# A change to a kernel

A Trainium2 kernel in raw Bass. Each change is traced through the code before it is run; then its result is given, and at the end why.

## The inputs

From the reference program:

~~~python
kernel_name = 'mk_dlrm_tower_d1_rec_r8_a3cba7'
~~~

The reference program's inputs, by name, type and shape:

~~~text
dense_ctx: float32 [2048, 16]
ids: int32 [2048, 32]
tbl_0: float32 [1000, 64]
tbl_1: float32 [12500, 64]
tbl_2: float32 [125000, 64]
tbl_3: float32 [1250, 64]
tbl_4: float32 [12500, 64]
tbl_5: float32 [1250, 64]
tbl_6: float32 [1250, 64]
tbl_7: float32 [1000, 64]
tbl_8: float32 [1000, 64]
tbl_9: float32 [1250, 64]
tbl_10: float32 [12500, 64]
tbl_11: float32 [1250, 64]
tbl_12: float32 [125000, 64]
tbl_13: float32 [1000, 64]
tbl_14: float32 [125000, 64]
tbl_15: float32 [1000, 64]
tbl_16: float32 [1250, 64]
tbl_17: float32 [1250, 64]
tbl_18: float32 [1000, 64]
tbl_19: float32 [1000, 64]
tbl_20: float32 [1000, 64]
tbl_21: float32 [1250, 64]
tbl_22: float32 [1250, 64]
tbl_23: float32 [12500, 64]
tbl_24: float32 [1000, 64]
tbl_25: float32 [1250, 64]
tbl_26: float32 [1000, 64]
tbl_27: float32 [1000, 64]
tbl_28: float32 [12500, 64]
tbl_29: float32 [12500, 64]
tbl_30: float32 [1000, 64]
tbl_31: float32 [1250, 64]
W_top1: float32 [512, 512]
b_top1: float32 [512]
W_top2: float32 [512, 256]
b_top2: float32 [256]
W_top3: float32 [256, 1]
~~~

## The kernel

This version passes the check below.

~~~python
from contextlib import ExitStack
import concourse.bass as bass
import numpy as np
from concourse import mybir
P = 128
BATCH, FIELDS, DIM = 2048, 32, 64
VOCAB = [1000, 12500, 125000, 1250, 12500, 1250, 1250, 1000, 1000, 1250, 12500, 1250, 125000, 1000, 125000, 1000,
         1250, 1250, 1000, 1000, 1000, 1250, 1250, 12500, 1000, 1250, 1000, 1000, 12500, 12500, 1000, 1250]
GATHERED = [f for v in (125000, 12500) for f in range(FIELDS) if VOCAB[f] == v]
SMALL = [f for v in (1250, 1000) for f in range(FIELDS) if VOCAB[f] == v]
NG = len(GATHERED)
SCANNED = GATHERED[-1]
SCAN_ROWS = VOCAB[SCANNED] // 125
FIRST_SCANNED = 2
DENSE = 16
PAIRS = [(i, j) for i in range(FIELDS - 1) for j in range(i + 1, FIELDS)]
H1, H2 = 512, 256
CHUNKS = BATCH // P
TILE_CHUNKS = 2
TB = TILE_CHUNKS * P
TILES = BATCH // TB
TURNS = TILES // 2
PACKS, STRIPS = 6, 4
SLOTS = PACKS * STRIPS
STRIP = P // STRIPS
BLOCKS = 125
ROWS = [10, 10, 8, 8]
RMAX = max(ROWS)
PARTS = 3
TABLE = []
for vocab in (1250, 1000):
    own = [f for f in SMALL if VOCAB[f] == vocab]
    TABLE += own + [None] * (SLOTS // 2 - len(own))
PAIRS_OF_PACKS = PACKS // 2
NUMBERS = SLOTS * BATCH // P
HALF = SLOTS // 2 * TB
PLACE = {f: n for n, f in enumerate(GATHERED + SMALL)}
SUMROWS = PARTS * FIELDS
KT = H1 // P
NT2 = H2 // P
PAIR_ROWS_LAST = len(PAIRS) - (KT - 1) * P
GATHERS = NG * TILE_CHUNKS
GROUPS = 3
PER_GROUP = GATHERS // GROUPS
LATER_GATHERS = GATHERS - TILE_CHUNKS
LATER_LAST = PER_GROUP - TILE_CHUNKS
BROADCASTS = STRIPS + STRIPS
SCAN_CHUNKS = 4
SCAN_PIECES = [(0, 112), (112, 13)]
ROUND = 12582912.0
BF16_ONE = np.uint16(0x3F80)
def constants():
    sum_rows = np.zeros((P, PACKS, SUMROWS))
    row_in_block = np.full(P, -1.0)
    for g in range(STRIPS):
        for part in range(PARTS):
            for r in range(ROWS[g]):
                p = g * STRIP + part * RMAX + r
                row_in_block[p] = r
                for q in range(PACKS):
                    if TABLE[g * PACKS + q] is not None:
                        sum_rows[p, q, part * FIELDS + PLACE[TABLE[g * PACKS + q]]] = 1
    pair = np.zeros((P, KT, 2, P))
    for n, ij in enumerate(PAIRS):
        for side in range(2):
            for part in range(PARTS):
                pair[part * FIELDS + PLACE[ij[side]], n // P, side, n % P] = 1
    scan = np.zeros((P, PARTS, SUMROWS))
    for part in range(PARTS):
        scan[:SCAN_ROWS, part, part * FIELDS + PLACE[SCANNED]] = 1
    ones = np.concatenate([scan.reshape(P, -1), sum_rows.reshape(P, -1), pair.reshape(P, -1), np.eye(P)], axis=1)
    rows = np.repeat([ROWS[0], ROWS[-1]], P // 2)
    counters = np.stack([np.arange(P), row_in_block, 1.0 / rows, -rows], axis=1).astype(np.float32)
    return ones.astype(np.uint16) * BF16_ONE, counters
def dlrm_tower(nc, ids_rows, ids_slots, ids_scan, dense_t, small_tables, tables, W1, b1, W2, b2, W3, ones, counters, out):
    fp32, bf16, i32 = mybir.dt.float32, mybir.dt.bfloat16, mybir.dt.int32
    small = mybir.dt.uint8
    ALU, ACT, AX = mybir.AluOpType, mybir.ActivationFunctionType, mybir.AxisListType
    ctx = ExitStack()
    with ctx:
        def sb(name, shape, dt):
            return ctx.enter_context(nc.sbuf_tensor(name, shape, dt))
        def pb(name):
            return ctx.enter_context(nc.psum_tensor(name, [P, 512], fp32))
        def sem(name):
            return ctx.enter_context(nc.semaphore(name))
        ones_sb = sb("ones_sb", list(ones.shape), bf16)
        ends = np.cumsum([PARTS * SUMROWS, PACKS * SUMROWS, KT * 2 * P, P]).tolist()
        sel_scan = ones_sb[0:SCAN_ROWS, 0:ends[0]].rearrange("p (k m) -> p k m", k=PARTS)
        sel_rows = ones_sb[:, ends[0]:ends[1]].rearrange("p (q m) -> p q m", q=PACKS)
        sel_pair = ones_sb[0:SUMROWS, ends[1]:ends[2]].rearrange("p (k s m) -> p k s m", k=KT, s=2)
        ident = ones_sb[:, ends[2]:ends[3]]
        count_sb = sb("count_sb", [P, 4], fp32)
        block_of_p, row_of_p, inverse_of_p, minus_rows_of_p = [count_sb[:, n:n + 1] for n in range(4)]
        W1_sb = sb("W1_sb", [P, KT, H1], fp32)
        W2_sb = sb("W2_sb", [P, KT, H2], fp32)
        W3_sb = sb("W3_sb", [P, NT2], fp32)
        b1_sb = sb("b1_sb", [P, KT], fp32)
        b2_sb = sb("b2_sb", [P, NT2], fp32)
        rows = sb("rows", [P, PACKS, sum(ROWS) * DIM], fp32)
        sums = sb("sums", [P, SLOTS, RMAX], fp32)
        rest = sb("rest", [P, 2, SLOTS, RMAX], fp32)
        sum_parts = sb("sum_parts", [P, SLOTS, STRIP], bf16)
        number = sb("number", [P, NUMBERS], i32)
        scaled = sb("scaled", [P, NUMBERS], fp32)
        block = sb("block", [P, NUMBERS], fp32)
        block_small = sb("block_small", [P, NUMBERS], small)
        row_small = sb("row_small", [P, NUMBERS], small)
        scan_rows = rows[:, 0:3, :].rearrange("p q n -> p (q n)")[:, 0:SCAN_ROWS * DIM]
        scan_sums = sb("scan_sums", [P, SCAN_ROWS], fp32)
        scan_rest = sb("scan_rest", [P, 2, SCAN_ROWS], fp32)
        scan_parts = sb("scan_parts", [P, PARTS, SCAN_ROWS], bf16)
        scan_number = sb("scan_number", [P, CHUNKS], i32)
        scan_scaled = sb("scan_scaled", [P, CHUNKS], fp32)
        scan_block = sb("scan_block", [P, CHUNKS], fp32)
        scan_small = sb("scan_small", [P, 2, CHUNKS], small)
        scan_dram = nc.dram_tensor("scan_dram", [2, BATCH], small).ap()
        scan_all = sb("scan_all", [P, 2, BATCH], small)
        scan_onehot = sb("scan_onehot", [P, 2, TB], bf16)
        scan_picked = sb("scan_picked", [P, 2, PARTS, TB], bf16)
        blocks_dram = nc.dram_tensor("blocks_dram", [2, TILES, HALF], small).ap()
        row_dram = nc.dram_tensor("row_dram", [2, TILES, HALF], small).ap()
        index = sb("index", [P, CHUNKS, FIELDS], i32)
        block_all = sb("block_all", [P, 2, SLOTS * TB], small)
        row_all = sb("row_all", [P, 2, PACKS, TB], small)
        onehot = sb("onehot", [P, 2, SLOTS, TB], bf16)
        picked = sb("picked", [P, 2, PACKS, TB], bf16)
        gathered = sb("gathered", [P, 2, GATHERS, DIM], fp32)
        gsum = sb("gsum", [P, 2, NG, TILE_CHUNKS], fp32)
        grest = sb("grest", [P, 2, 2, NG, TILE_CHUNKS], fp32)
        gparts = sb("gparts", [P, 2, TILE_CHUNKS, PARTS, FIELDS], bf16)
        sums_t = sb("sums_t", [SUMROWS, 2, TB], bf16)
        right = sb("right", [P, 2, 2, TB], fp32)
        z = sb("z", [P, 2, KT, TB], fp32)
        h1 = sb("h1", [P, KT, TB], fp32)
        h2 = sb("h2", [P, NT2, TB], fp32)
        y_all = sb("y_all", [P, CHUNKS], fp32)
        ps_look = [pb("ps_look0"), pb("ps_look1")]
        ps_s = pb("ps_s")
        ps_left, ps_right = pb("ps_left"), pb("ps_right")
        ps_h1 = [pb("ps_h1a"), pb("ps_h1b")]
        ps_h2 = pb("ps_h2")
        ps_sum = ps_s[0:SUMROWS, 0:TB]
        ps_second = [ps_h2[:, 0:TB], ps_h1[0][:, 0:TB]]
        ps_y = ps_h1[1][:, 0:TILE_CHUNKS]
        ids_in = sem("ids_in")
        const_in = sem("const_in")
        count_in = sem("count_in")
        first_weights_in = sem("first_weights_in")
        weights_in = sem("weights_in")
        bias_in = sem("bias_in")
        table_in = [sem(f"table_in{s}") for s in range(SLOTS)]
        blocks_found = sem("blocks_found")
        blocks_stored = sem("blocks_stored")
        broadcast_in = [sem(f"broadcast_in{b}") for b in range(2)]
        index_in = sem("index_in")
        dense_in = [sem(f"dense_in{b}") for b in range(2)]
        gather_in = [[sem(f"gather_in{b}{g}") for g in range(GROUPS)] for b in range(2)]
        dve_step = sem("dve_step")
        tables_split = sem("tables_split")
        onehot_built = sem("onehot_built")
        looked_up = sem("looked_up")
        row_picked = sem("row_picked")
        gather_summed = sem("gather_summed")
        scan_table_in = [sem(f"scan_table_in{k}") for k in range(SCAN_CHUNKS)]
        scan_numbers_in = sem("scan_numbers_in")
        scan_split = sem("scan_split")
        scan_onehot_built = sem("scan_onehot_built")
        scan_looked_up = sem("scan_looked_up")
        scan_row_picked = sem("scan_row_picked")
        gather_split = sem("gather_split")
        sums_in_psum = sem("sums_in_psum")
        sums_copied = sem("sums_copied")
        pairs_in_psum = sem("pairs_in_psum")
        right_copied = sem("right_copied")
        z_ready = sem("z_ready")
        h1_in_psum = sem("h1_in_psum")
        h1_ready = sem("h1_ready")
        h2_in_psum = sem("h2_in_psum")
        h2_ready = sem("h2_ready")
        y_in_psum = sem("y_in_psum")
        y_free = sem("y_free")
        out_written = sem("out_written")
        def slots_of(q):
            return [s for s in range(q, SLOTS, PACKS) if TABLE[s] is not None]
        def columns(s):
            g = s // PACKS
            return slice(sum(ROWS[:g]) * DIM, sum(ROWS[:g + 1]) * DIM)
        def load_pack(eng, q):
            for s in slots_of(q):
                eng.dma_start(rows[:, q, columns(s)], small_tables[q, :, columns(s)]).then_inc(table_in[s], 16)
        bl = ctx.enter_context(nc.Block())
        @bl.sync
        def _(sp):
            W = PACKS * TB
            def load_tile(t, b):
                for g in range(STRIPS):
                    sp.dma_start(block_all[:, b, g * W:(g + 1) * W],
                                 blocks_dram[g // 2, bass.ds(t, 1), g % 2 * W:(g % 2 + 1) * W].broadcast_to([P, W])
                                 ).then_inc(broadcast_in[b], 16)
            def load_rows(t, b):
                for g in range(STRIPS):
                    sp.dma_start(row_all[g * STRIP:(g + 1) * STRIP, b, :, :].rearrange("p q n -> p (q n)"),
                                 row_dram[g // 2, bass.ds(t, 1), g % 2 * W:(g % 2 + 1) * W].broadcast_to([STRIP, W])
                                 ).then_inc(broadcast_in[b], 16)
            def load_dense(t, b):
                sp.dma_start(z[PAIR_ROWS_LAST:P, b, KT - 1, :], dense_t[bass.ds(t, 1), :, :].rearrange("o d n -> (o d) n")
                             ).then_inc(dense_in[b], 16)
            sp.dma_start(number[:, :], ids_slots).then_inc(ids_in, 16)
            sp.dma_start(scan_number[:, :], ids_scan).then_inc(ids_in, 16)
            sp.dma_start(count_sb[:, :], counters).then_inc(count_in, 16)
            sp.dma_start(index[:, :, :], ids_rows).then_inc(index_in, 16)
            load_pack(sp, 0)
            sp.wait_ge(blocks_found, 4)
            sp.dma_start(blocks_dram.rearrange("h t n -> (h t n)").rearrange("(p x) -> p x", p=P), block_small[:, :]
                         ).then_inc(blocks_stored, 16)
            sp.dma_start(row_dram.rearrange("h t n -> (h t n)").rearrange("(p x) -> p x", p=P), row_small[:, :]
                         ).then_inc(blocks_stored, 16)
            sp.dma_start(scan_dram.rearrange("s (p x) -> p s x", p=P),
                         scan_small[:, :, :]).then_inc(blocks_stored, 16)
            load_pack(sp, 1)
            sp.wait_ge(blocks_stored, 48)
            load_tile(0, 0)
            load_rows(0, 0)
            for q in range(2, PACKS):
                load_pack(sp, q)
            sp.dma_start(ones_sb[:, :], ones.bitcast(bf16)).then_inc(const_in, 16)
            load_dense(0, 0)
            for k in range(KT):
                sp.dma_start(W1_sb[:, k, :], W1[k * P:(k + 1) * P, :]).then_inc(first_weights_in, 16)
            load_tile(1, 1)
            load_rows(1, 1)
            sp.dma_start(scan_all[:, :, :], scan_dram.rearrange("(o s) n -> o s n", o=1).broadcast_to([P, 2, BATCH])
                         ).then_inc(scan_numbers_in, 16)
            load_dense(1, 1)
            sp.dma_start(b1_sb[:, :], b1).then_inc(bias_in, 16)
            sp.dma_start(b2_sb[:, :], b2).then_inc(bias_in, 16)
            sp.dma_start(W3_sb[:, :], W3).then_inc(weights_in, 16)
            sp.dma_start(W2_sb[:, :, :], W2.rearrange("(k p) n -> p k n", p=P)).then_inc(weights_in, 16)
            with sp.Fori(0, TURNS - 1) as turn:
                for b in range(2):
                    t = turn * 2 + b
                    sp.wait_ge(onehot_built, t + 1)
                    load_tile(t + 2, b)
                    sp.wait_ge(row_picked, t * PAIRS_OF_PACKS + PAIRS_OF_PACKS)
                    load_rows(t + 2, b)
                    sp.wait_ge(h1_in_psum, t * 2 + 2)
                    load_dense(t + 2, b)
            sp.wait_ge(y_free, TILES + 1)
            sp.dma_start(out, y_all[:, :]).then_inc(out_written, 16)
            sp.wait_ge(out_written, 16)
        @bl.gpsimd
        def _(pool):
            pool.wait_ge(index_in, 16)
            for t in range(TILES):
                b = t % 2
                for n in range(GATHERS if t < FIRST_SCANNED else LATER_GATHERS):
                    f, c = divmod(n, TILE_CHUNKS)
                    if t >= 2 and n % PER_GROUP == 0:
                        pool.wait_ge(gather_summed, (t - 2) * GROUPS + n // PER_GROUP + 1)
                    pool.indirect_dma_start(
                        gathered[:, b, n, :], None, tables[GATHERED[f]],
                        bass.IndirectOffsetOnAxis(index[:, t * TILE_CHUNKS + c, GATHERED[f]:GATHERED[f] + 1], 0)
                    ).then_inc(gather_in[b][n // PER_GROUP], 16)
        @bl.scalar
        def _(act):
            act.nop().then_inc(y_free, 1)
            def copy_sums(t, b):
                act.wait_ge(sums_in_psum, t + 1)
                act.activation(sums_t[:, b, :], ps_sum, ACT.Copy).then_inc(sums_copied, 1)
            def copy_right(t, half, ps):
                act.wait_ge(pairs_in_psum, t * 2 + half + 1)
                act.activation(right[:, half, :, :].rearrange("p k n -> p (k n)"), ps[:, :], ACT.Copy
                               ).then_inc(right_copied, 1)
            def second_units(t, k):
                act.wait_ge(h2_in_psum, t * NT2 + k + 1)
                act.activation(h2[:, k, :], ps_second[k], ACT.Relu, bias=b2_sb[:, k:k + 1]).then_inc(h2_ready, 1)
            def prepare_apart(t, b):
                copy_sums(t, b)
                copy_right(t, 0, ps_right)
                copy_right(t, 1, ps_h1[1])
            def tile(t, b, prepare):
                for k in range(KT):
                    if k % 2 == 0:
                        act.wait_ge(h1_in_psum, t * 2 + k // 2 + 1)
                    act.activation(h1[:, k, :], ps_h1[k // 2][:, k % 2 * TB:(k % 2 + 1) * TB], ACT.Relu,
                                   bias=b1_sb[:, k:k + 1]).then_inc(h1_ready, 1)
                    if prepare and k == 1:
                        copy_sums(t + 1, 1 - b)
                for k in range(NT2):
                    if prepare:
                        copy_right(t + 1, k, ps_right)
                    second_units(t, k)
                act.wait_ge(y_in_psum, t + 1)
                act.activation(y_all[:, bass.ds(t * TILE_CHUNKS, TILE_CHUNKS)], ps_y, ACT.Copy
                               ).then_inc(y_free, 1)
            prepare_apart(0, 0)
            w = SCAN_ROWS // SCAN_CHUNKS * DIM
            act.wait_ge(tables_split, 2)
            for k in range(SCAN_CHUNKS):
                for first, n in SCAN_PIECES:
                    act.dma_start(scan_rows[first:first + n, k * w:(k + 1) * w],
                                  tables[SCANNED].rearrange("(p r) d -> p (r d)", r=SCAN_ROWS)[
                                      first:first + n, k * w:(k + 1) * w]).then_inc(scan_table_in[k], 16)
            act.wait_ge(bias_in, 32)
            with act.Fori(0, TURNS - 1) as turn:
                for b in range(2):
                    tile(turn * 2 + b, b, True)
            tile(TILES - 2, 0, True)
            tile(TILES - 1, 1, False)
        @bl.vector
        def _(dve):
            steps = [0]
            SPLIT_STEPS = 4
            def step(instruction, base=0):
                steps[0] += 1
                instruction.then_inc(dve_step, 1)
                dve.wait_ge(dve_step, base + steps[0])
            def split(parts, value, left, base=0):
                step(dve.tensor_copy(parts[0], value), base)
                step(dve.tensor_tensor(left[0], value, parts[0], ALU.subtract), base)
                step(dve.tensor_copy(parts[1], left[0]), base)
                step(dve.tensor_tensor(left[1], left[0], parts[1], ALU.subtract), base)
                return dve.tensor_copy(parts[2], left[1])
            def build_onehot(t, b, arrivals, scan):
                dve.wait_ge(broadcast_in[b], arrivals)
                dve.tensor_scalar(onehot[:, b, :, :].rearrange("p s n -> p (s n)"), block_all[:, b, :],
                                  block_of_p, None, ALU.is_equal).then_inc(onehot_built, 1)
                if scan:
                    dve.wait_ge(scan_numbers_in, 16)
                    dve.tensor_scalar(scan_onehot[:, b, :], scan_all[:, 0, bass.ds(t * TB, TB)], block_of_p, None, ALU.is_equal
                                      ).then_inc(scan_onehot_built, 1)
            def pick_rows(t, b, i):
                dve.wait_ge(looked_up, t * PAIRS_OF_PACKS + i + 1)
                dve.scalar_tensor_tensor(
                    picked[:, b, 2 * i:2 * i + 2, :].rearrange("p q n -> p (q n)"),
                    row_all[:, b, 2 * i:2 * i + 2, :].rearrange("p q n -> p (q n)"),
                    row_of_p, ps_look[i % 2][:, :], ALU.is_equal, ALU.mult).then_inc(row_picked, 1)
            def pick_scan_rows(t, b):
                for i, parts in enumerate((slice(0, 2), slice(2, 3))):
                    dve.wait_ge(scan_looked_up, (t - FIRST_SCANNED) * 2 + i + 1)
                    k = parts.stop - parts.start
                    dve.scalar_tensor_tensor(
                        scan_picked[0:SCAN_ROWS, b, parts, :],
                        scan_all[0:SCAN_ROWS, 1:2, bass.ds(t * TB, TB)].broadcast_to([SCAN_ROWS, k, TB]), block_of_p[0:SCAN_ROWS, :],
                        ps_look[1 - i][0:SCAN_ROWS, 0:k * TB].rearrange("p (k n) -> p k n", k=k),
                        ALU.is_equal, ALU.mult).then_inc(scan_row_picked, 1)
            def sum_gathered(t, b, arrivals, last_gathers, base):
                for g in range(GROUPS):
                    dve.wait_ge(gather_in[b][g], arrivals[g])
                    first = g * PER_GROUP
                    n = slice(first, first + (PER_GROUP if g < GROUPS - 1 else last_gathers))
                    dve.tensor_reduce(gsum[:, b, :, :].rearrange("p f c -> p (f c)")[:, n],
                                      gathered[:, b, n, :], AX.X, ALU.add).then_inc(gather_summed, 1)
                dve.wait_ge(gather_summed, t * GROUPS + GROUPS)
                split([gparts[:, b, :, k, 0:NG].rearrange("p c f -> p f c") for k in range(PARTS)],
                      gsum[:, b, :, :], [grest[:, b, k, :, :] for k in range(2)], base).then_inc(gather_split, 1)
            def multiply_pairs(t, b, half, ps=ps_left):
                dve.wait_ge(right_copied, t * 2 + half + 1)
                if half == 0:
                    dve.tensor_tensor(z[:, b, 0:2, :].rearrange("p k n -> p (k n)"), ps[:, :],
                                      right[:, 0, :, :].rearrange("p k n -> p (k n)"), ALU.mult).then_inc(z_ready, 1)
                else:
                    dve.tensor_tensor(z[:, b, 2, :], ps[:, 0:TB], right[:, 1, 0, :], ALU.mult
                                      ).then_inc(z_ready, 1)
                    dve.tensor_tensor(z[0:PAIR_ROWS_LAST, b, 3, :], ps[0:PAIR_ROWS_LAST, TB:2 * TB],
                                      right[0:PAIR_ROWS_LAST, 1, 1, :], ALU.mult).then_inc(z_ready, 1)
            dve.wait_ge(ids_in, 32)
            dve.wait_ge(count_in, 16)
            step(dve.tensor_scalar(scaled[:, :], number[:, :], inverse_of_p, -0.45, ALU.mult, ALU.add))
            step(dve.tensor_scalar(block[:, :], scaled[:, :], ROUND, -ROUND, ALU.add, ALU.add))
            dve.tensor_copy(block_small[:, :], block[:, :]).then_inc(blocks_found, 1)
            dve.scalar_tensor_tensor(row_small[:, :], block[:, :], minus_rows_of_p, number[:, :], ALU.mult, ALU.add
                                     ).then_inc(blocks_found, 1)
            step(dve.tensor_scalar(scan_scaled[:, :], scan_number[:, :], 1.0 / SCAN_ROWS, -0.495, ALU.mult, ALU.add))
            step(dve.tensor_scalar(scan_block[:, :], scan_scaled[:, :], ROUND, -ROUND, ALU.add, ALU.add))
            dve.tensor_copy(scan_small[:, 0, :], scan_block[:, :]).then_inc(blocks_found, 1)
            dve.scalar_tensor_tensor(scan_small[:, 1, :], scan_block[:, :], -float(SCAN_ROWS), scan_number[:, :],
                                     ALU.mult, ALU.add).then_inc(blocks_found, 1)
            for b in range(2):
                dve.memset(scan_picked[:, b, :, :], 0.0).then_inc(scan_row_picked, 1)
            dve.memset(sum_parts[:, :, :], 0.0).then_inc(dve_step, 1)
            dve.memset(gparts[:, :, :, :, :], 0.0).then_inc(dve_step, 1)
            dve.memset(sums[:, :, :], 0.0).then_inc(dve_step, 1)
            steps[0] += 3
            dve.wait_ge(dve_step, steps[0])
            for i in range(PAIRS_OF_PACKS):
                for q in (2 * i, 2 * i + 1):
                    for s in slots_of(q):
                        dve.wait_ge(table_in[s], 16)
                        dve.tensor_reduce(sums[:, s, 0:ROWS[s // PACKS]],
                                          rows[:, q, columns(s)].rearrange("p (r d) -> p r d", d=DIM),
                                          AX.X, ALU.add).then_inc(dve_step, 1)
                        steps[0] += 1
                dve.wait_ge(dve_step, steps[0])
                def of_pair(x):
                    return x.rearrange("p (g q) r -> p g q r", g=STRIPS)[:, :, 2 * i:2 * i + 2, :]
                split([of_pair(sum_parts[:, :, k * RMAX:(k + 1) * RMAX]) for k in range(PARTS)],
                      of_pair(sums[:, :, :]), [of_pair(rest[:, k, :, :]) for k in range(2)]).then_inc(tables_split, 1)
                if i == 0:
                    build_onehot(0, 0, 16 * BROADCASTS, False)
                if i == 1:
                    pick_rows(0, 0, 0)
                    pick_rows(0, 0, 1)
            arrivals = [16 * PER_GROUP] * GROUPS
            sum_gathered(0, 0, arrivals, PER_GROUP, 0)
            pick_rows(0, 0, 2)
            build_onehot(1, 1, 16 * BROADCASTS, False)
            multiply_pairs(0, 0, 0)
            multiply_pairs(0, 0, 1, ps_h1[0])
            for i in range(PAIRS_OF_PACKS):
                pick_rows(1, 1, i)
            sum_gathered(1, 1, arrivals, PER_GROUP, 0)
            for b in range(2):
                step(dve.memset(gsum[:, b, NG - 1, :], 0.0))
            def sum_scanned(k):
                w = SCAN_ROWS // SCAN_CHUNKS
                dve.wait_ge(scan_table_in[k], 16 * len(SCAN_PIECES))
                step(dve.tensor_reduce(scan_sums[0:BLOCKS, k * w:(k + 1) * w],
                                       scan_rows[0:BLOCKS, k * w * DIM:(k + 1) * w * DIM].rearrange(
                                           "p (r d) -> p r d", d=DIM), AX.X, ALU.add))
                if k == SCAN_CHUNKS - 1:
                    split([scan_parts[0:BLOCKS, k, :] for k in range(PARTS)], scan_sums[0:BLOCKS, :],
                          [scan_rest[0:BLOCKS, k, :] for k in range(2)]).then_inc(scan_split, 1)
            def tile(t, b, turn, base, scan_now=False):
                build_onehot(t + 2, b, (turn + 2) * 16 * BROADCASTS, True)
                if scan_now:
                    sum_scanned(0)
                pick_rows(t + 2, b, 0)
                pick_rows(t + 2, b, 1)
                multiply_pairs(t + 1, 1 - b, 0)
                if scan_now:
                    sum_scanned(1)
                pick_rows(t + 2, b, 2)
                multiply_pairs(t + 1, 1 - b, 1)
                if scan_now:
                    sum_scanned(2)
                    sum_scanned(3)
                later = [(turn + 2) * 16 * PER_GROUP] * (GROUPS - 1)
                sum_gathered(t + 2, b, later + [(turn + 1) * 16 * LATER_LAST + 16 * PER_GROUP], LATER_LAST, base)
            tile(0, 0, 0, 0, scan_now=True)
            pick_scan_rows(2, 0)
            tile(1, 1, 0, 0)
            before = steps[0]
            with dve.Fori(1, TURNS - 1) as turn:
                for b in range(2):
                    t = turn * 2 + b
                    steps[0] = before
                    pick_scan_rows(t + 1, 1 - b)
                    tile(t, b, turn, (t - 2) * SPLIT_STEPS)
            pick_scan_rows(TILES - 1, 1)
            multiply_pairs(TILES - 1, 1, 0)
            multiply_pairs(TILES - 1, 1, 1)
        @bl.tensor
        def _(pe):
            def look_up(t, b, i):
                for q in (2 * i, 2 * i + 1):
                    for g in range(STRIPS):
                        s = g * PACKS + q
                        last = pe.matmul(ps_look[i % 2][g * STRIP:(g + 1) * STRIP, q % 2 * TB:(q % 2 + 1) * TB],
                                         sum_parts[:, s, :], onehot[:, b, s, :], start=True, stop=True,
                                         tile_position=(0, g * STRIP))
                last.then_inc(looked_up, 1)
            def look_up_scanned(t, b, i):
                pe.wait_ge(scan_split, 1)
                pe.wait_ge(scan_onehot_built, t - FIRST_SCANNED + 1)
                pe.wait_ge(row_picked, t * PAIRS_OF_PACKS + i + 2)
                for part in ((0, 1), (2,))[i]:
                    last = pe.matmul(ps_look[1 - i][0:SCAN_ROWS, part % 2 * TB:(part % 2 + 1) * TB],
                                     scan_parts[0:BLOCKS, part, :], scan_onehot[0:BLOCKS, b, :],
                                     start=True, stop=True)
                last.then_inc(scan_looked_up, 1)
            def transposed_sums(t, b, scanned):
                pe.wait_ge(row_picked, t * PAIRS_OF_PACKS + PAIRS_OF_PACKS)
                for q in range(PACKS):
                    pe.matmul(ps_sum, sel_rows[:, q, :], picked[:, b, q, :], start=(q == 0), stop=False)
                if scanned:
                    pe.wait_ge(scan_row_picked, t * 2)
                    for part in range(PARTS):
                        pe.matmul(ps_sum, sel_scan[:, part, :], scan_picked[0:SCAN_ROWS, b, part, :],
                                  start=False, stop=False)
                pe.wait_ge(gather_split, t + 1)
                for c in range(TILE_CHUNKS):
                    last = pe.matmul(ps_sum[:, c * P:(c + 1) * P],
                                     gparts[:, b, c, :, :].rearrange("p k f -> p (k f)"), ident,
                                     start=False, stop=(c == TILE_CHUNKS - 1))
                last.then_inc(sums_in_psum, 1)
            def pair_factors(t, b, half, banks=(ps_left, ps_right)):
                for k in range(2):
                    for side, ps in enumerate(banks):
                        last = pe.matmul(ps[:, k * TB:(k + 1) * TB], sel_pair[:, 2 * half + k, side, :],
                                         sums_t[:, b, :], start=True, stop=True)
                last.then_inc(pairs_in_psum, 1)
            def prepare_apart(t, b):
                transposed_sums(t, b, False)
                pe.wait_ge(sums_copied, t + 1)
                pair_factors(t, b, 0)
                pair_factors(t, b, 1, ps_h1)
            def tile(t, b, prepare, look, first=False, scanned=True):
                pe.wait_ge(dense_in[b], (t + 2 - b) * 8)
                pe.wait_ge(z_ready, t * 3 + 3)
                for n in range(KT):
                    if n == 1 and scanned:
                        for i in range(2):
                            look_up_scanned(t + 1, 1 - b, i)
                    if n == 1 and first:
                        pe.wait_ge(row_picked, PAIRS_OF_PACKS + 1)
                        look_up(1, 1, PAIRS_OF_PACKS - 1)
                    if n == 2:
                        if prepare:
                            transposed_sums(t + 1, 1 - b, True)
                        pe.wait_ge(y_free, t + 1)
                    for k in range(KT):
                        last = pe.matmul(ps_h1[n // 2][:, n % 2 * TB:(n % 2 + 1) * TB],
                                         W1_sb[:, k, n * P:(n + 1) * P], z[:, b, k, :],
                                         start=(k == 0), stop=(k == KT - 1))
                    if n % 2:
                        last.then_inc(h1_in_psum, 1)
                if look:
                    pe.wait_ge(onehot_built, t + 3)
                    look_up(t + 2, b, 0)
                    look_up(t + 2, b, 1)
                for n in range(NT2):
                    if prepare:
                        if n == 0:
                            pe.wait_ge(sums_copied, t + 2)
                        else:
                            pe.wait_ge(z_ready, t * 3 + 4)
                        pair_factors(t + 1, 1 - b, n)
                    if n == 0:
                        pe.wait_ge(weights_in, 32)
                    for k in range(KT):
                        if n == 0:
                            pe.wait_ge(h1_ready, t * KT + k + 1)
                        last = pe.matmul(ps_second[n], W2_sb[:, k, n * P:(n + 1) * P], h1[:, k, :],
                                         start=(k == 0), stop=(k == KT - 1))
                    last.then_inc(h2_in_psum, 1)
                    if look and n == 0:
                        pe.wait_ge(row_picked, (t + 2) * PAIRS_OF_PACKS + 1)
                        look_up(t + 2, b, 2)
                pe.wait_ge(h2_ready, t * NT2 + NT2)
                for c in range(TILE_CHUNKS):
                    for k in range(NT2):
                        last = pe.matmul(ps_y[:, c:c + 1], h2[:, k, c * P:(c + 1) * P], W3_sb[:, k:k + 1],
                                         start=(k == 0), stop=(k == NT2 - 1))
                last.then_inc(y_in_psum, 1)
            pe.wait_ge(onehot_built, 1)
            for i in range(PAIRS_OF_PACKS):
                pe.wait_ge(tables_split, i + 1)
                if i == PAIRS_OF_PACKS - 1:
                    pe.wait_ge(row_picked, 1)
                look_up(0, 0, i)
            pe.wait_ge(const_in, 16)
            prepare_apart(0, 0)
            pe.wait_ge(onehot_built, 2)
            look_up(1, 1, 0)
            look_up(1, 1, 1)
            pe.wait_ge(first_weights_in, 16 * KT)
            tile(0, 0, True, True, first=True, scanned=False)
            tile(1, 1, True, True)
            with pe.Fori(1, TURNS - 1) as turn:
                for b in range(2):
                    tile(turn * 2 + b, b, True, True)
            tile(TILES - 2, 0, True, False)
            tile(TILES - 1, 1, False, False, scanned=False)
def kernel(**inputs):
    import concourse.bacc as _bacc
    from concourse.bass_utils import run_bass_kernel_spmd as _run
    nc = _bacc.Bacc("TRN2", target_bir_lowering=False, num_devices=1)
    a = {k: np.ascontiguousarray(v) for k, v in inputs.items()}
    ids = a["ids"].reshape(P, CHUNKS, FIELDS)
    by_slot = ids[:, :, [SMALL[0] if f is None else f for f in TABLE]]
    by_slot = by_slot.reshape(P, TILES, TILE_CHUNKS, 2, SLOTS // 2).transpose(3, 1, 4, 2, 0)
    ones, counters = constants()
    packed = np.zeros((PACKS, P, sum(ROWS) * DIM), np.float32)
    for s, f in enumerate(TABLE):
        g, q = divmod(s, PACKS)
        if f is not None:
            packed[q, :BLOCKS, sum(ROWS[:g]) * DIM:sum(ROWS[:g + 1]) * DIM] = a[f"tbl_{f}"].reshape(BLOCKS, -1)
    arrays = {
        "ids_rows": ids,
        "small_tables": packed,
        "ids_slots": by_slot.reshape(P, NUMBERS),
        "ids_scan": ids[:, :, SCANNED].T.reshape(P, CHUNKS),
        "dense_t": a["dense_ctx"].reshape(P, TILES, TILE_CHUNKS, DENSE).transpose(1, 3, 2, 0).reshape(TILES, DENSE, TB),
        "W1": a["W_top1"], "b1": a["b_top1"].reshape(KT, P).T,
        "W2": a["W_top2"], "b2": a["b_top2"].reshape(NT2, P).T,
        "W3": a["W_top3"].reshape(NT2, P).T, "ones": ones, "counters": counters,
    }
    for f in GATHERED:
        arrays[f"tbl_{f}"] = a[f"tbl_{f}"]
    arrays = {k: np.ascontiguousarray(v) for k, v in arrays.items()}
    ap = {k: nc.dram_tensor(f"in_{k}", v.shape, mybir.dt.from_np(v.dtype), kind="ExternalInput").ap()
          for k, v in arrays.items()}
    out = nc.dram_tensor("out_y", (P, CHUNKS), mybir.dt.float32, kind="ExternalOutput").ap()
    dlrm_tower(nc, ap["ids_rows"], ap["ids_slots"], ap["ids_scan"], ap["dense_t"], ap["small_tables"],
               {f: ap[f"tbl_{f}"] for f in GATHERED},
               ap["W1"], ap["b1"], ap["W2"], ap["b2"], ap["W3"], ap["ones"], ap["counters"], out)
    r = _run(nc, [{f"in_{k}": v for k, v in arrays.items()}], core_ids=[0])
    return r.results[0]["out_y"].reshape(BATCH, 1)
~~~

## The check

Each version is built for the chip and then run in the instruction-level simulator with its race detector on. The run must end, and the outputs must be finite and agree with the reference within bounds. A version can fail by a data race, a semaphore race, a deadlock, NaN or inf, wrong values, a read of memory that it has not written, or a refusal by the build. The simulator fills memory that was never written with NaN and refuses most reads of bytes that still belong to an earlier tile.

## Change 1, to the kernel above

~~~diff
--- before.py
+++ after.py
@@ -47,6 +47,7 @@
 BROADCASTS = STRIPS + STRIPS
 SCAN_CHUNKS = 4
 SCAN_PIECES = [(0, 112), (112, 13)]
+WARM_UP = 10
 ROUND = 12582912.0
 BF16_ONE = np.uint16(0x3F80)
 def constants():
@@ -134,15 +135,15 @@
         z = sb("z", [P, 2, KT, TB], fp32)
         h1 = sb("h1", [P, KT, TB], fp32)
         h2 = sb("h2", [P, NT2, TB], fp32)
-        y_all = sb("y_all", [P, CHUNKS], fp32)
+        y_all = sb("y_all", [1, BATCH], fp32)
         ps_look = [pb("ps_look0"), pb("ps_look1")]
         ps_s = pb("ps_s")
         ps_left, ps_right = pb("ps_left"), pb("ps_right")
         ps_h1 = [pb("ps_h1a"), pb("ps_h1b")]
         ps_h2 = pb("ps_h2")
         ps_sum = ps_s[0:SUMROWS, 0:TB]
-        ps_second = [ps_h2[:, 0:TB], ps_h1[0][:, 0:TB]]
-        ps_y = ps_h1[1][:, 0:TILE_CHUNKS]
+        ps_second = [ps_h2[:, 0:TB], ps_s[:, TB:2 * TB]]
+        ps_y = ps_h1[1][0:1, 0:TB]
         ids_in = sem("ids_in")
         const_in = sem("const_in")
         count_in = sem("count_in")
@@ -179,7 +180,7 @@
         h2_in_psum = sem("h2_in_psum")
         h2_ready = sem("h2_ready")
         y_in_psum = sem("y_in_psum")
-        y_free = sem("y_free")
+        y_copied = sem("y_copied")
         out_written = sem("out_written")
         def slots_of(q):
             return [s for s in range(q, SLOTS, PACKS) if TABLE[s] is not None]
@@ -246,7 +247,7 @@
                     load_rows(t + 2, b)
                     sp.wait_ge(h1_in_psum, t * 2 + 2)
                     load_dense(t + 2, b)
-            sp.wait_ge(y_free, TILES + 1)
+            sp.wait_ge(y_copied, TILES)
             sp.dma_start(out, y_all[:, :]).then_inc(out_written, 16)
             sp.wait_ge(out_written, 16)
         @bl.gpsimd
@@ -264,7 +265,6 @@
                     ).then_inc(gather_in[b][n // PER_GROUP], 16)
         @bl.scalar
         def _(act):
-            act.nop().then_inc(y_free, 1)
             def copy_sums(t, b):
                 act.wait_ge(sums_in_psum, t + 1)
                 act.activation(sums_t[:, b, :], ps_sum, ACT.Copy).then_inc(sums_copied, 1)
@@ -279,7 +279,12 @@
                 copy_sums(t, b)
                 copy_right(t, 0, ps_right)
                 copy_right(t, 1, ps_h1[1])
-            def tile(t, b, prepare):
+            def copy_results(t):
+                act.wait_ge(y_in_psum, t + 1)
+                act.activation(y_all[:, bass.ds(t * TB, TB)], ps_y, ACT.Copy).then_inc(y_copied, 1)
+            def tile(t, b, prepare, first=False):
+                if not first:
+                    copy_results(t - 1)
                 for k in range(KT):
                     if k % 2 == 0:
                         act.wait_ge(h1_in_psum, t * 2 + k // 2 + 1)
@@ -291,9 +296,6 @@
                     if prepare:
                         copy_right(t + 1, k, ps_right)
                     second_units(t, k)
-                act.wait_ge(y_in_psum, t + 1)
-                act.activation(y_all[:, bass.ds(t * TILE_CHUNKS, TILE_CHUNKS)], ps_y, ACT.Copy
-                               ).then_inc(y_free, 1)
             prepare_apart(0, 0)
             w = SCAN_ROWS // SCAN_CHUNKS * DIM
             act.wait_ge(tables_split, 2)
@@ -303,11 +305,14 @@
                                   tables[SCANNED].rearrange("(p r) d -> p (r d)", r=SCAN_ROWS)[
                                       first:first + n, k * w:(k + 1) * w]).then_inc(scan_table_in[k], 16)
             act.wait_ge(bias_in, 32)
-            with act.Fori(0, TURNS - 1) as turn:
+            tile(0, 0, True, first=True)
+            tile(1, 1, True)
+            with act.Fori(1, TURNS - 1) as turn:
                 for b in range(2):
                     tile(turn * 2 + b, b, True)
             tile(TILES - 2, 0, True)
             tile(TILES - 1, 1, False)
+            copy_results(TILES - 1)
         @bl.vector
         def _(dve):
             steps = [0]
@@ -496,10 +501,17 @@
                 pe.wait_ge(sums_copied, t + 1)
                 pair_factors(t, b, 0)
                 pair_factors(t, b, 1, ps_h1)
+            def third_layer(t):
+                pe.wait_ge(h2_ready, t * NT2 + NT2)
+                for k in range(NT2):
+                    last = pe.matmul(ps_y, W3_sb[:, k:k + 1], h2[:, k, :], start=(k == 0), stop=(k == NT2 - 1))
+                last.then_inc(y_in_psum, 1)
             def tile(t, b, prepare, look, first=False, scanned=True):
                 pe.wait_ge(dense_in[b], (t + 2 - b) * 8)
                 pe.wait_ge(z_ready, t * 3 + 3)
                 for n in range(KT):
+                    if n == 1 and not first:
+                        third_layer(t - 1)
                     if n == 1 and scanned:
                         for i in range(2):
                             look_up_scanned(t + 1, 1 - b, i)
@@ -509,7 +521,8 @@
                     if n == 2:
                         if prepare:
                             transposed_sums(t + 1, 1 - b, True)
-                        pe.wait_ge(y_free, t + 1)
+                        if not first:
+                            pe.wait_ge(y_copied, t)
                     for k in range(KT):
                         last = pe.matmul(ps_h1[n // 2][:, n % 2 * TB:(n % 2 + 1) * TB],
                                          W1_sb[:, k, n * P:(n + 1) * P], z[:, b, k, :],
@@ -538,19 +551,16 @@
                     if look and n == 0:
                         pe.wait_ge(row_picked, (t + 2) * PAIRS_OF_PACKS + 1)
                         look_up(t + 2, b, 2)
-                pe.wait_ge(h2_ready, t * NT2 + NT2)
-                for c in range(TILE_CHUNKS):
-                    for k in range(NT2):
-                        last = pe.matmul(ps_y[:, c:c + 1], h2[:, k, c * P:(c + 1) * P], W3_sb[:, k:k + 1],
-                                         start=(k == 0), stop=(k == NT2 - 1))
-                last.then_inc(y_in_psum, 1)
             pe.wait_ge(onehot_built, 1)
             for i in range(PAIRS_OF_PACKS):
+                if i == PAIRS_OF_PACKS - 1:
+                    pe.wait_ge(const_in, 16)
+                    for k in range(WARM_UP):
+                        pe.matmul(ps_h2[:, :], ident, ones_sb[:, 0:512], start=True, stop=True)
                 pe.wait_ge(tables_split, i + 1)
                 if i == PAIRS_OF_PACKS - 1:
                     pe.wait_ge(row_picked, 1)
                 look_up(0, 0, i)
-            pe.wait_ge(const_in, 16)
             prepare_apart(0, 0)
             pe.wait_ge(onehot_built, 2)
             look_up(1, 1, 0)
@@ -563,6 +573,7 @@
                     tile(turn * 2 + b, b, True, True)
             tile(TILES - 2, 0, True, False)
             tile(TILES - 1, 1, False, False, scanned=False)
+            third_layer(TILES - 1)
 def kernel(**inputs):
     import concourse.bacc as _bacc
     from concourse.bass_utils import run_bass_kernel_spmd as _run
@@ -592,9 +603,9 @@
     arrays = {k: np.ascontiguousarray(v) for k, v in arrays.items()}
     ap = {k: nc.dram_tensor(f"in_{k}", v.shape, mybir.dt.from_np(v.dtype), kind="ExternalInput").ap()
           for k, v in arrays.items()}
-    out = nc.dram_tensor("out_y", (P, CHUNKS), mybir.dt.float32, kind="ExternalOutput").ap()
+    out = nc.dram_tensor("out_y", (1, BATCH), mybir.dt.float32, kind="ExternalOutput").ap()
     dlrm_tower(nc, ap["ids_rows"], ap["ids_slots"], ap["ids_scan"], ap["dense_t"], ap["small_tables"],
                {f: ap[f"tbl_{f}"] for f in GATHERED},
                ap["W1"], ap["b1"], ap["W2"], ap["b2"], ap["W3"], ap["ones"], ap["counters"], out)
     r = _run(nc, [{f"in_{k}": v for k, v in arrays.items()}], core_ids=[0])
-    return r.results[0]["out_y"].reshape(BATCH, 1)
+    return r.results[0]["out_y"].reshape(CHUNKS, P).T.reshape(BATCH, 1)
~~~

### Trace

1. The diff, hunk by hunk.
- Adds `WARM_UP = 10`.
- `y_all` goes from `[P, CHUNKS]` to `[1, BATCH]` fp32. `ps_second[1]` moves from `ps_h1[0]` to `ps_s[:, TB:2 * TB]`. `ps_y` becomes `ps_h1[1][0:1, 0:TB]`.
- `y_free` becomes `y_copied`, without the opening nop. SP waits `y_copied >= TILES`.
- ACT: the result copy of tile t-1 opens tile t; tiles 0 and 1 are peeled; `copy_results(TILES - 1)` ends the stream.
- PE: `third_layer(t - 1)` runs at n == 1 of tile t with swapped operands, and the last one runs at the end. The n == 2 wait is `y_copied >= t`, skipped for the first tile.
- PE: `const_in` is awaited before the third pack pair, followed by ten matmuls into `ps_h2`.
- Host: output is `(1, BATCH)`, with a new reorder.

2. Space. `y_all` now takes 8192 B per partition instead of 64. Does SBUF still hold it? `rows` 55296, `onehot` 24576, `block_all` 12288, `gathered` 9216, `W1_sb` and `z` 8192 each, `y_all` 8192: 125952. `picked` 6144, `W2_sb`, `scan_all`, `right`, `h1` 4096 each, `ones_sb` 4032, `row_all` and `scan_picked` 3072 each, `index` and `h2` 2048 each: 36800. The small remainder is about 15 KB. The sum is about 178000 B, against the roughly 208 KiB usable that the Trainium skill's SBUF page gives. It fits.

3. Third layer shapes. `pe.matmul(ps_y, W3_sb[:, k:k + 1], h2[:, k, :], ...)`: stationary [128, 1], moving [128, 256], output [1, 256] fp32 = 1 KiB, inside one bank. k = 0 starts and k = 1 stops, and nothing else is issued to that bank between them. `W3_sb` is covered by `weights_in >= 32`, awaited in tile 0 before the first `third_layer(0)` in tile 1.

4. `ps_y` in `ps_h1[1]`. Who last used the bank before `third_layer(t-1)`? ACT reads it for h1 units k = 2, 3 of tile t-1. PE waited `h1_ready` up to (t-1)*4+4 in that tile's second layer, so those reads are over. ACT then waits `y_in_psum >= t` and copies, incrementing `y_copied` to t. PE waits `y_copied >= t` before n = 2 writes the bank; the n = 0 and 1 groups use `ps_h1[0]`. For t = 1: `y_in_psum` 1, `y_copied` 1, wait 1. For t = 4 (turn 2, b = 0): 4, 4, 4. For t = 7: 7. The final `third_layer(7)` makes 8 and SP waits 8.

5. Tile 0 skips the n == 2 wait. `ps_h1[1]` was read by `copy_right(0, 1, ps_h1[1])`. PE passes `z_ready >= 3` at tile 0's top; DVE's second `multiply_pairs` waits `right_copied >= 2`, which follows that copy. DVE's own read of `ps_h1[0]` also precedes `z_ready` 3. Closed.

6. `ps_second[1]` now shares a bank with `ps_sum`. Can its start flag erase live accumulation bits? In tile t, `transposed_sums(t+1)` completes its whole group at n == 2; the second layer's n = 1 group comes later in PE order. The PSUM page says a start clears bits, not data, so neither finished result is lost. The next `transposed_sums(t+2)` comes after `third_layer(t)`, by which time the other half has been read too.

7. Same-bank collision on `ps_s`. ACT `copy_sums(t+1)` reads columns 0:256 while PE might write 256:512. PE waits `sums_copied >= t + 2` at n == 0, before that write. In tile 7 there is no preparation, but tile 6 waited `sums_copied >= 8` for tile 7's sums. In the other direction, `second_units(t, 1)` reads columns 256:512 and `transposed_sums(t+2)` writes columns 0:256 in tile t+1 at n == 2. `third_layer(t)` at n == 1 first waits `h2_ready >= t * 2 + 2`. That wait has moved across the tile boundary but still precedes the write.

8. What else did the removed end-of-tile wait protect? `ps_h1[0]` is written at n = 0 of tile t+1 before `third_layer(t)`. Its only remaining readers are ACT's h1 units 0 and 1 of tile t, covered by `h1_ready`. `ps_h2` is rewritten in tile t+1's second layer, after the `h2_ready` wait. SBUF `h2` is overwritten by `second_units(t, 0)` after ACT has waited `y_in_psum >= t`, so `third_layer(t-1)` has finished reading it. SBUF `h1` for tile t+1 is written only after later PE groups completed, and matmuls complete in program order.

9. Could moving the copy create a cycle? ACT tile t first waits for `third_layer(t-1)`, behind PE's `z_ready >= 3t+3` and n = 0. That needs DVE `multiply_pairs(t)`, which needs `right_copied` 2t+2, produced in ACT tile t-1. `h2_ready` 2t is also produced in ACT tile t-1. Nothing PE needs before `third_layer(t-1)` sits behind ACT's new wait. The scanned lookups behind it wait only for DVE, whose `pick_rows(t+1, ...)` uses lookups issued in PE tile t-1. No cycle forms. With TURNS = 4, ACT covers 0, 1, then turns 1 and 2 (t = 2..5), then 6 and 7: each once.

10. Warm-up. PE waits `const_in >= 16` and reads `ident` and `ones_sb[:, 0:512]`. `ones_sb` is 288 + 576 + 1024 + 128 = 2016 columns wide and fully written by one DMA. Output is 512 fp32, exactly one bank, with bf16 operands matching each other. `ps_h2` has no reader until `second_units(0, 0)`, which waits for the real group, started afresh by the same engine after the warm-up. Is the constant load dependent on PE? Before it SP waits only `blocks_found` and `blocks_stored`, from DVE and DMA. DVE meanwhile needs `looked_up` 1 and 2, issued by PE at i = 0 and 1 before the new wait. The later `sel_rows` reads remain covered by the same earlier wait.

11. Output addresses. ACT writes `y_all[:, bass.ds(t * TB, TB)]`, called with t-1: tile 0 at 0, tile 3 at 768, tile 7 at 1792, ending at 2048. All bytes are written before SP's DMA. Position is chunk*128 + p; ids were reshaped to `(P, CHUNKS, FIELDS)`, so batch row is p*16 + chunk. `reshape(CHUNKS, P).T.reshape(BATCH, 1)` gives that order. The subtracted loop expression has the same form as DVE's `(t - 2) * SPLIT_STEPS`, an ordinary affine value, never negative because the loop starts at turn 1.

12. No fault was found. The riskiest new access is the second layer's half of `ps_s` beside the sums; PE's `sums_copied >= t + 2` closes one direction and `third_layer`'s `h2_ready` wait before n == 2 closes the other. The forecast is a pass, with small residual doubt over builder treatment of the one-column stationary operand and the unread warm-up writes.

Verdict before the run: it passes the check (chance of passing: 92 in 100).

### Result

The version passed the check.

## Why change 1 passed

A near version failed with a data race:

~~~text
PsumBankConflict: PSUM bank conflict (core 0): PE WRITE(ps_h1a) and the earlier Activation READ(ps_h1a) both use PSUM bank 5, partitions 0-31, and nothing orders them: the earlier instruction is Activation instruction #20 and engine PE is only synchronized with Activation instructions through #19.
Prior Instruction I-644 : ACT Activation wait:S[h2_in_psum]>=2 out=[dt.float32@h2_set+256:[[512, 128], [1, 256]]] in=[dt.float32@ps_h1a_set:[[512, 128], [1, 256]], dt.float32@b2_sb_set+1:[[2, 128], [1, 1]], 1, 0] func=ActivationFunctionType.Relu  update:S[h2_ready]++1
[cut]
~~~

From that version to this one:

~~~diff
--- before.py
+++ after.py
@@ -143,5 +143,5 @@
         ps_h2 = pb("ps_h2")
         ps_sum = ps_s[0:SUMROWS, 0:TB]
-        ps_second = [ps_h2[:, 0:TB], ps_h1[0][:, 0:TB]]
+        ps_second = [ps_h2[:, 0:TB], ps_s[:, TB:2 * TB]]
         ps_y = ps_h1[1][0:1, 0:TB]
         ids_in = sem("ids_in")
~~~

The weak place is the removed end-of-tile `pe.wait_ge(h2_ready, t * NT2 + NT2)`. It now sits in `third_layer(t - 1)`, called at `n == 1`, so tile t's `n == 0` group writes `ps_h1[0]` before PE waits for ACT's last second-layer read. In the passing version that read is on `ps_s[:, TB:2 * TB]`. The `n == 0` group then meets only the old h1 reads, which the `h1_ready` waits cover. `ps_s` is next written by `transposed_sums` at `n == 2`, after `third_layer`'s wait. The opposite direction is held by `pe.wait_ge(sums_copied, t + 2)`.

The near version kept `ps_h1[0][:, 0:TB]`. Its message shows I-644, waiting `h2_in_psum` >= 2 and reading `ps_h1a`: `second_units(0, 1)`. The PE write is likely tile 1's `n == 0` group, since the message prints no PE instruction. Its `z_ready` wait of 6 reaches only the preceding `copy_right(1, 1, ps_right)`, which fits ACT #19 against #20.

The kernel before the change also used `ps_h1[0]`, but there the end-of-tile wait preceded the next tile. The deciding rule, two engines on one bank and quadrant must be ordered, is in the message and in the Trainium skill's PSUM page.

The trace in hindsight. The forecast was right. Steps 6 to 8 decided it: step 7 closes both directions on `ps_s`, and step 8 asks what the removed wait protected, finding that `ps_h1[0]` keeps only readers "covered by h1_ready". The trace did not spell out that the old placement of `ps_second[1]` would have raced. The space terms, 125952 plus 36800 plus about 15 KB, recount correctly, as do the 2016 columns of `ones_sb`. Step 11 rested partly on a guess about the builder accepting `bass.ds` of a subtracted loop expression. The pass settles that doubt and the one over the one-column stationary operand, for the build and simulator; a chip was not run.

To carry over. When a cross-engine wait is moved later past the next tile's first matmul group, list each PSUM bank that group writes and check that every reader the wait used to cover is on another bank or covered by an earlier wait.
